# A change to a kernel

A Trainium2 kernel in raw Bass. Each change is traced through the code before it is run; then its result is given, and at the end why.

## The inputs

From the reference program:

~~~python
kernel_name = 'mk_adaln_d1_jaxref_r4_ee35c0'
~~~

The reference program's inputs, by name, type and shape:

~~~text
L0_attn_x: float32 [2, 2048, 256]
L0_attn_Wq: float32 [256, 1024]
L0_attn_Wk: float32 [256, 1024]
L0_attn_Wv: float32 [256, 1024]
L0_attn_Wo: float32 [1024, 256]
L0_ffn_g1: float32 [256]
L0_ffn_g2: float32 [256]
L0_ffn_Wq: float32 [256, 256]
L0_ffn_Wkc: float32 [64, 256]
L0_ffn_Wvc: float32 [64, 256]
L0_ffn_Wo: float32 [256, 256]
L0_ffn_Wr: float32 [8, 256]
L0_ffn_expert_bias: float32 [8]
L0_ffn_sW1: float32 [256, 256]
L0_ffn_sW2: float32 [256, 256]
L0_ffn_sW3: float32 [256, 256]
L0_ffn_eW1: float32 [8, 256, 256]
L0_ffn_eW2: float32 [8, 256, 256]
L0_ffn_eW3: float32 [8, 256, 256]
L0_c: float32 [2, 256]
L0_wmod: float32 [256, 1536]
~~~

## The kernel

This version passes the check below. Parts that the changes do not touch are left out, as marked.

~~~python
from contextlib import ExitStack
import concourse.bass as bass
from concourse import mybir
ALU = mybir.AluOpType
ACT = mybir.ActivationFunctionType
AX = mybir.AxisListType
F32 = mybir.dt.float32
F32R = mybir.dt.float32r
BF16 = mybir.dt.bfloat16
P = 128
D = 256
KD = D // P
NB = 2
SEQ = 2048
TOK = NB * SEQ
CH = 512
CT = CH // P
NC = SEQ // CH
NT = SEQ // P
EPS_LN = 1e-5
EPS_RMS = 1e-6
H1 = 16
DH = 64
WIN = 64
HP = H1 // 2
KW = WIN + P
NEG = -3.0e38
H2 = 4
KT = SEQ // P
# ... lines 30 to 35 stand in the diff
    def __enter__(self):
        return self
    def take(self, name):
        self.taken.append(self.nc.alloc_semaphore(name))
        return self.taken[-1]
    def __exit__(self, *failure):
        if failure[0] is None:
            self.nc.all_engine_barrier()
            self.nc.clear_and_free_semaphores(self.taken)
            self.nc.all_engine_barrier()
def modulation_rows(nc, sems, block_name, ctx, A, rows, bc, plus_one):
    sb = lambda n, s, d: ctx.enter_context(nc.sbuf_tensor(block_name + n, s, d))
    c_raw = sb("c_raw", [P, KD, NB], F32)
    c_silu = sb("c_silu", [P, KD, NB], F32)
    c_wide = sb("c_wide", [P, KD, NB, P], F32)
    wmod = sb("wmod", [P, KD, len(rows), D], F32)
    ps = [ctx.enter_context(nc.psum_tensor(f"{block_name}mod_ps{i}", [P, 512], F32)) for i in range(2)]
    s_in, s_silu, s_wide, s_mm, s_out = (
        sems.take(block_name + n) for n in ("mod_in", "mod_silu", "mod_wide", "mod_mm", "mod_out"))
    def load(sp):
        sp.dma_start(c_raw[:], A["cT"]).then_inc(s_in, 16)
        for j, row in enumerate(rows):
            sp.dma_start(wmod[:, :, j, :], A["wmod"][:, :, row, :]).then_inc(s_in, 16)
    def scalar(act):
        act.wait_ge(s_in, 16 * (1 + len(rows)))
        nc.scalar.activation(c_silu[:], c_raw[:], ACT.Silu).then_inc(s_silu, 1)
    def tensor(pe):
        pe.wait_ge(s_wide, 1)
        n = 0
        for j in range(len(rows)):
            for b in range(NB):
# ... lines 67 to 73 left out
    def vector(dve):
        dve.wait_ge(s_silu, 1)
        nc.vector.tensor_copy(c_wide[:].rearrange("p k b m -> p (k b) m"),
                              c_silu[:].rearrange("p k (b o) -> p (k b) o", o=1).to_broadcast([P, KD * NB, P])
                              ).then_inc(s_wide, 1)
        n = 0
        for j in range(len(rows)):
            for b in range(NB):
# ... lines 82 to 96 left out
def n_of(rows):
    return NB * len(rows)
# ... lines 99 to 105 left out
def windowed_attention(nc, sems, A, x1):
    with ExitStack() as ctx:
# ... lines 108 to 112 left out
        mask = sb("mask", [P, NC, KW], BF16)
        mask0 = sb("mask0", [P, KW], BF16)
        bc = sb("bc", [P, 3, NB, D], F32)
        gate_abs = sb("gate_abs", [P, NB, D], F32)
        with ExitStack() as c2:
            raw = c2.enter_context(nc.sbuf_tensor("wa_raw", [P, KD * 3 * H1 * DH], F32))
            raw_o = c2.enter_context(nc.sbuf_tensor("wa_raw_o", [P, H1 * D], F32))
            sem = lambda n: sems.take("wa0_" + n)
            s_w, s_hi, s_lo, s_id, s_m, s_g = (sem(n) for n in ("w", "hi", "lo", "id", "m", "g"))
            load, mscalar, mtensor, mvector, (s_bc, n_bc) = modulation_rows(
                nc, sems, "wa0_", c2, A, (0, 1, 2), bc, (False, True, False))
# ... lines 124 to 160 left out
            def _(pool):
# ... lines 162 to 167 left out
                nc.gpsimd.affine_select(out=mask[:], in_=mask[:], compare_op=ALU.is_ge, fill=NEG, base=0,
                                        pattern=[[0, NC], [1, KW]], channel_multiplier=-1).then_inc(s_m, 1)
                pool.wait_ge(s_m, 2)
                nc.gpsimd.affine_select(out=mask[:], in_=mask[:], compare_op=ALU.is_ge, fill=NEG, base=WIN,
                                        pattern=[[0, NC], [-1, KW]], channel_multiplier=1).then_inc(s_m, 1)
# ... lines 173 to 176 left out
        xr = sb("xr", [P, CT, D], F32)
# ... lines 178 to 181 left out
        newton = sb("newton", [P, CT], F32)
        hT = [sb(f"hT{s}", [P, KD, CH], F32R) for s in ("hi", "lo")]
        v_st = sb("v_st", [P, CT + 1, H1, P], F32R)
        kk = [sb(f"k{s}", [P, 2, WIN + CH], F32R) for s in ("hi", "lo")]
        k_halo = [sb(f"k_halo{s}", [P, HP, 2, WIN], F32R) for s in ("hi", "lo")]
        q_st = sb("q_st", [P, 2, CH], F32R)
        RING = 6
        prob = sb("prob", [P, RING, 2, 2 * P], F32)
        nmax = sb("nmax", [P, RING, 2], F32)
        rsum = sb("rsum", [P, RING, 2], F32)
        rinv = sb("rinv", [P, RING, 2], F32)
        PTW = (CT + 1) * KW
        pT = [sb(f"pT{s}", [P, 2, PTW], F32R) for s in ("hi", "lo")]
        oT = [sb(f"oT{s}", [P, 2, CH], F32R) for s in ("hi", "lo")]
        b_q, b_k = bank("b_q"), bank("b_k")
        b_s = [bank("b_s0"), bank("b_s1")]
        b_t, b_o = bank("b_t"), bank("b_o")
        b_wo = [bank("b_wo0"), bank("b_wo1")]
        names = ("nwt x xr bn ag var sd rs xn hm h hT hhi hlo vp vhi vlo vhalo s ttr exp rc pn t thi tlo pv ohi olo wo "
                 "pq pk qhi qlo khi klo kdup krest ksave mask res1 res2 out init carrier").split()
        S = {n: sems.take("wa_" + n) for n in names}
        PER = dict(x=16, xr=16, bn=CT, ag=CT, nwt=3, var=1, sd=1, rs=1, xn=CT, hm=CT, h=CT, hT=KD, hhi=KD, hlo=KD,
                   vp=2 * CT, vhi=2 * CT, vlo=2 * CT, vhalo=16, s=HP * CT, ttr=HP * CT, exp=HP * CT, rc=HP * CT,
                   pn=HP * CT, t=HP * CT, thi=HP * CT, tlo=HP * CT, pv=2 * HP, ohi=2 * HP, olo=2 * HP, wo=2 * HP,
                   pq=HP, pk=HP, qhi=HP, qlo=HP, khi=HP, klo=HP, kdup=64 * HP, krest=32 * HP, ksave=32 * HP,
                   mask=1, res1=CT, res2=1, out=16)
        INIT = 8
        block = ctx.enter_context(nc.Block())
        def chunks(eng, body):
            with eng.Fori(0, NB) as b:
# ... lines 212 to 218 stand in the diff
        def pt_places(t):
            halo = 0 if t == 0 else KW * t + P
            own = KW * CT + WIN if t == CT - 1 else KW * (t + 1)
            if own == halo + WIN:
                return [(0, KW, halo)]
            return [(0, WIN, halo), (WIN, KW, own)]
        BLOCK_AT = [0] + [P * j for j in range(CT - 1)] + [CH - KW]
        @block.sync
        def _(sp):
            def body(need, b, c, g):
                def restore(i):
                    for w in range(2):
                        sp.dma_start(kk[w][:, :, 0:WIN].bitcast(F32), k_halo[w][:, i, :, :].bitcast(F32)).then_inc(S["krest"], 16)
                need("hlo", 0)
                need("h", 0)
                need("hT", 0, apart=True)
                sp.dma_start(xa[:], A["x"][:, bass.ds(g * CT, CT), :]).then_inc(S["x"], 16)
                need("out", 0, apart=True)
                sp.dma_start(xr[:], A["x"][:, bass.ds(g * CT, CT), :]).then_inc(S["xr"], 16)
                need("pv", 0)
                sp.dma_start(v_st[WIN:P, 0, :, :].bitcast(F32), v_st[WIN:P, CT, :, :].bitcast(F32)).then_inc(S["vhalo"], 16)
                for i in range(HP):
                    need("s", CT * i)
                    need("ksave", 32 * i)
                    restore(i)
                    need("khi", i + 1)
                    sp.dma_start(kk[0][64:P, 0, WIN:].bitcast(F32), kk[0][0:64, 0, WIN:].bitcast(F32)).then_inc(S["kdup"], 16)
                    sp.dma_start(kk[0][0:64, 1, WIN:].bitcast(F32), kk[0][64:P, 1, WIN:].bitcast(F32)).then_inc(S["kdup"], 16)
                    need("klo", i + 1)
                    sp.dma_start(kk[1][64:P, 0, WIN:].bitcast(F32), kk[1][0:64, 0, WIN:].bitcast(F32)).then_inc(S["kdup"], 16)
                    sp.dma_start(kk[1][0:64, 1, WIN:].bitcast(F32), kk[1][64:P, 1, WIN:].bitcast(F32)).then_inc(S["kdup"], 16)
                    need("kdup", 64 * (i + 1))
                    need("krest", 32 * (i + 1))
                    for w in range(2):
                        sp.dma_start(k_halo[w][:, i, :, :].bitcast(F32), kk[w][:, :, CH:].bitcast(F32)).then_inc(S["ksave"], 16)
                need("res2", 1, apart=True)
# ... lines 255 to 262 stand in the diff
            nc.gpsimd.memset(v_st[0:WIN, 0, :, :].bitcast(F32), 0.0).then_inc(S["init"], 1)
            for w in range(2):
                nc.gpsimd.memset(k_halo[w][:].bitcast(F32), 0.0).then_inc(S["init"], 1)
            nc.gpsimd.memset(prob[:, :, :, 0:WIN], 0.0).then_inc(S["init"], 1)
            nc.gpsimd.memset(mask0[:], 0.0).then_inc(S["init"], 1)
            def body(need, b, c, g):
                for t in range(CT):
                    need("xn", t + 1, apart=True)
                    nc.gpsimd.tensor_tensor(xa[:, t, :], xa[:, t, :], bc[:, 1, bass.ds(b, 1), :].rearrange("p o d -> p (o d)"),
                                            ALU.mult).then_inc(S["hm"], 1)
                    need("hm", t + 1, apart=True)
                    nc.gpsimd.tensor_tensor(xa[:, t, :], xa[:, t, :], bc[:, 0, bass.ds(b, 1), :].rearrange("p o d -> p (o d)"),
                                            ALU.add).then_inc(S["h"], 1)
                for i in range(HP):
                    for t in range(CT):
                        r = (CT * i + t) % RING
                        need("rc", CT * i + t + 1, apart=True)
                        for hd in range(2):
                            p = prob[:, r, hd, WIN:]
                            x = nc.gpsimd.tensor_scalar(p, p, rinv[:, r, hd:hd + 1], 1.0, ALU.mult, ALU.mult)
                        x.then_inc(S["pn"], 1)
            pool.wait_ge(S["init"], INIT)
            chunks(pool, body)
        @block.scalar
        def _(act):
# ... lines 288 to 307 left out
            def k_hi(need, i):
                need("pk", i + 1)
                need("s", CT * i)
                need("ksave", 32 * i)
# ... lines 312 to 317 left out
            def body(need, b, c, g):
# ... lines 319 to 331 left out
                for i in range(HP + 1):
                    now, last = i < HP, i > 0
# ... lines 334 to 344 left out
                    if i + 1 < HP:
# ... lines 346 to 355 left out
        def _(dve):
# ... lines 357 to 394 left out
            def body(need, b, c, g):
# ... lines 396 to 423 left out
                for i in range(HP + 1):
                    now, last = i < HP, i > 0
# ... lines 426 to 434 left out
                        ttr(need, i, 3)
                    if last:
                        t_lo(need, i - 1, 1)
                    if now:
                        recip(need, i, 2)
                    if i + 1 < HP:
                        q_lo(need, i + 1)
                    if now:
                        recip(need, i, 3)
                    if i + 1 < HP:
                        k_lo(need, i + 1)
                    if last:
                        t_lo(need, i - 1, 2)
                        t_lo(need, i - 1, 3)
                        o_lo(need, i - 1, 0)
                        o_lo(need, i - 1, 1)
                need("wo", 2 * HP)
                need("xr", 16)
                for t in range(CT):
                    nc.vector.tensor_tensor(xa[:, t, :], b_wo[t // 2][:, D * (t % 2):D * (t % 2) + D],
                                            bc[:, 2, bass.ds(b, 1), :].rearrange("p o d -> p (o d)"), ALU.mult).then_inc(S["res1"], 1)
                need("res1", CT)
                nc.vector.tensor_tensor(xr[:], xr[:], xa[:], ALU.add).then_inc(S["res2"], 1)
# ... lines 458 to 463 stand in the diff
                    for k in range(KD):
                        x = nc.tensor.matmul(out, wqkv[a][:, k, col0:col0 + P], hT[e][:, k, :],
                                             start=(n == 0 and k == 0), stop=(n == 2 and k == KD - 1))
                return x
            def pq(need, i):
                need("qlo", i)
                project(b_q[:], P * i, need).then_inc(S["pq"], 1)
            def pk(need, i):
                need("klo", i)
                project(b_k[:], H1 * DH + P * i, need).then_inc(S["pk"], 1)
            def scores(need, i, t):
                n = CT * i + t
                if t == 0:
                    need("qlo", i + 1)
                    need("kdup", 64 * (i + 1))
                    need("krest", 32 * (i + 1))
                    need("klo", i + 1)
                need("ttr", n - 1)
                for hd in range(2):
                    for w in range(2):
                        x = nc.tensor.matmul(b_s[t % 2][:, KW * hd:KW * hd + KW], q_st[:, hd, P * t:P * t + P],
                                             kk[w][:, hd, P * t:P * t + KW], start=(w == 0), stop=(w == 1))
                x.then_inc(S["s"], 1)
# ... lines 487 to 504 left out
            def out_proj(need, i, hd, ts):
                need("olo", 2 * i + hd + 1)
                for t in ts:
                    for n, (a, e) in enumerate(SPLIT3):
                        first = i == 0 and hd == 0 and n == 0
                        x = nc.tensor.matmul(b_wo[t // 2][:, D * (t % 2):D * (t % 2) + D], oT[a][:, hd, P * t:P * t + P],
                                             wo[e][:, 2 * i + hd, :], start=(first and t % 2 == 0),
                                             stop=(i == HP - 1 and hd == 1 and n == 2), skip_group_check=True)
                if ts[-1] == CT - 1:
                    x.then_inc(S["wo"], 1)
            def body(need, b, c, g):
# ... lines 516 to 536 left out
                for i in range(HP + 2):
                    now, last, before = i < HP, 0 < i <= HP, i > 1
# ... lines 539 to 551 left out
                    if i + 1 < HP:
# ... lines 553 to 568 left out
def split_weights(nc, sems, name, sources):
    s_w, s_hi, s_lo = (sems.take(f"{name}_{n}") for n in ("raw", "hi", "lo"))
# ... lines 571 to 589 left out
def latent_attention(nc, sems, A, x1, x2):
    with ExitStack() as ctx:
# ... lines 592 to 597 left out
        bc = sb("bc", [P, 2, NB, D], F32)
        g1 = sb("g1", [P, D], F32)
        with ExitStack() as c2:
            raw = lambda n, s: c2.enter_context(nc.sbuf_tensor("la_raw_" + n, s, F32))
            rq, rk, rv, ro = raw("q", [P, KD * H2 * P]), raw("k", [P, KD * P]), raw("v", [P, KD * D]), raw("o", [P, H2 * D])
            s_id = sems.take("la0_id")
            s_g1 = sems.take("la0_g1")
            flat = lambda w: [x[:].rearrange("p a b -> p (a b)") for x in w]
            flat4 = lambda w: [x[:].rearrange("p a b c -> p (a b c)") for x in w]
            load, mscalar, mtensor, mvector, (s_bc, n_bc) = modulation_rows(
                nc, sems, "la0_", c2, A, (3, 4), bc, (False, True))
            wload, wscalar, wvector = split_weights(nc, sems, "la0_w", [
# ... lines 610 to 640 left out
        var = sb("var", [P, CT], F32)
        newton = sb("newton", [P, CT], F32)
        rrms = sb("rrms", [P, CT], F32)
        ms = sb("ms", [P, CT], F32)
        nxT = [sb(f"nxT{s}", [P, KD, CH], F32R) for s in ("hi", "lo")]
        q_st = sb("q_st", [P, H2, SEQ], F32R)
        kk = [sb(f"k{s}", [P, SEQ], F32R) for s in ("hi", "lo")]
        v_st = sb("v_st", [P, KT, P], F32R)
        q_now = sb("q_now", [P, H2, P], F32R)
        prob = sb("prob", [P, H2, SEQ], F32)
        HALF = SEQ // 2
        mx = sb("mx", [P, H2, 2], F32)
        nmax = sb("nmax", [P, H2], F32)
        rsum = sb("rsum", [P, H2, 2], F32)
        rtot = sb("rtot", [P, H2], F32)
        rinv = sb("rinv", [P, H2], F32)
        pT = [sb(f"pT{s}", [P, KT, 2, P], F32R) for s in ("hi", "lo")]
        oT = [sb(f"oT{s}", [P, H2, P], F32R) for s in ("hi", "lo")]
        b_s = ctx.enter_context(nc.psum_tensor("la_b_s", [P, 4, 512], F32))
        b_t = [ctx.enter_context(nc.psum_tensor(f"la_b_t{i}", [P, 512], F32)) for i in range(2)]
        b_o = ctx.enter_context(nc.psum_tensor("la_b_o", [P, 512], F32))
        b_y = ctx.enter_context(nc.psum_tensor("la_b_y", [P, 512], F32))
        PREP = dict(x=16, bn=CT, ag=CT, nwt=3, var=1, sd=1, rs=1, xn=CT, hm=CT, h=CT, keep=1, sq=CT, ms=1, sd2=1, rs2=1, nwt2=3, nr=CT,
                    nx=CT, nT=KD, nhi=KD, nlo=KD, qp=H2, qhi=H2, qlo=H2, kp=1, khi=1, klo=1, vp=2, vhi=2, vlo=2)
        TILE = dict(qn=H2, s=2 * H2, mxp=2 * H2, mxt=H2, nm=H2, exp=2 * H2, rt=H2, rc=H2, pn=H2, t=4 * H2, thi=4 * H2,
                    tlo=4 * H2, pv=2, ohi=2, olo=2, y=1, res=1)
        S = {n: sems.take("la_" + n) for n in [*PREP, *TILE, "carrier"]}
        block = ctx.enter_context(nc.Block())
        def phases(eng, prep, tile, drain):
# ... lines 670 to 687 stand in the diff
                tile(lambda name, n, apart=False: tiles_need(name, n, apart), b, 0, True)
# ... lines 689 to 697 stand in the diff
                drain(lambda name, k, apart=False: tiles_need(name, NT * TILE[name] + k, apart), b)
        @block.sync
        def _(sp):
            def prep(need, b, c):
                need("nT", 0)
                sp.dma_start(xa[:], x1[:, bass.ds((b * NC + c) * CT, CT), :]).then_inc(S["x"], 16)
            phases(sp, prep, lambda *a: None, lambda *a: None)
        @block.gpsimd
        def _(pool):
            def prep(need, b, c):
                for t in range(CT):
                    for j, (was, now) in zip((1, 0), (("xn", "hm"), ("hm", "h"))):
                        need(was, t + 1, apart=True)
                        nc.gpsimd.tensor_tensor(xa[:, t, :], xa[:, t, :], bc[:, j, bass.ds(b, 1), :].rearrange("p o d -> p (o d)"),
                                                ALU.mult if j else ALU.add).then_inc(S[now], 1)
                for t in range(CT):
                    need("nr", t + 1, apart=True)
                    nc.gpsimd.tensor_tensor(xa[:, t, :], xa[:, t, :], g1[:], ALU.mult).then_inc(S["nx"], 1)
            def tile(need, b, n, first):
                for h in range(H2):
                    if first:
                        need("qlo", None, apart=True)
                    need("s", 2 * (h - H2) + 2, apart=True)
                    nc.gpsimd.tensor_copy(q_now[:, h, :], q_st[:, h, bass.ds(n * P, P)]).then_inc(S["qn"], 1)
# ... lines 722 to 783 left out
        def _(dve):
            def lo(out, psum, hi):
                return nc.vector.tensor_tensor(out, psum, hi.bitcast(F32), ALU.subtract)
            def prep(need, b, c):
# ... lines 788 to 803 left out
                nc.vector.tensor_copy(x2[:, bass.ds((b * NC + c) * CT, CT), :], xa[:]).then_inc(S["keep"], 1)
# ... lines 805 to 852 left out
                need("ohi", pair + 1)
                lo(oT[1][:, 2 * k:2 * k + 2, :], b_o[:, 0:2 * P].rearrange("p (h n) -> p h n", h=2),
                   oT[0][:, 2 * k:2 * k + 2, :]).then_inc(S["olo"], 1)
            def add_y(need, b, n):
                need("y", 0)
                at = x2[:, bass.ds(b * NT + n, 1), :].rearrange("p o d -> p (o d)")
                nc.vector.tensor_tensor(at, b_y[:, 0:D], at, ALU.add).then_inc(S["res"], 1)
            def tile(need, b, n, first):
                for m in range(H2):
                    maxes(need, m, m)
                    if m % 2 == 0 and not first:
                        o_lo(need, (m - 4) // 2, ((m - 4) // 2) % 2)
                    if m >= 2 or not first:
                        t_lo(need, m - 2, (m - 2) % H2)
                    sums(need, m, m)
                    if m == 3 and not first:
                        add_y(need, b, n - 1)
            def drain(need, b):
                for m in range(H2):
                    if m % 2 == 0:
                        o_lo(need, (m - 4) // 2, ((m - 4) // 2) % 2)
                    if m < 2:
                        t_lo(need, m - 2, (m - 2) % H2)
                add_y(need, b, NT - 1)
# ... lines 877 to 882 stand in the diff
                        x = nc.tensor.matmul(out, left(a, k), right(e, k), start=(n == 0 and k == 0),
                                             stop=(n == 2 and k == KD - 1), skip_group_check=True)
                return x
            def prep(need, b, c):
                need("olo", 0)
                need("tlo", 0)
                need("vlo", 0)
                need("klo", 0)
                for k in range(KD):
                    need("nx", CT)
                    for t in range(CT):
                        x = nc.tensor.transpose(b_t[k][:, P * t:P * t + P], xa[:, t, P * k:P * k + P], ident[:])
                    x.then_inc(S["nT"], 1)
                need("nlo", KD)
                need("exp", 0)
                need("qlo", 0)
                for h in range(H2):
                    product(b_s[:, h, :], lambda a, k: wq[a][:, k, h, :], lambda e, k: nxT[e][:, k, :]).then_inc(S["qp"], 1)
                product(b_t[0][:], lambda a, k: wk[a][:, k, :], lambda e, k: nxT[e][:, k, :]).then_inc(S["kp"], 1)
                for j in range(2):
                    for i in range(2):
                        t = 2 * j + i
                        for n, (a, e) in enumerate(SPLIT3):
                            for k in range(KD):
# ... lines 907 to 965 left out
def experts(nc, sems, A, x1, x2, out):
    NX = NE + 1
    NG = TOK // CH
    TT = TOK // P
    with ExitStack() as ctx:
        sb = lambda n, s, d: ctx.enter_context(nc.sbuf_tensor("ex_" + n, s, d))
        bc = sb("bc", [P, 1, NB, D], F32)
        gate_size = sb("gate_size", [P, NB, D], F32)
# ... lines 974 to 978 left out
        with ExitStack() as c2:
            raw = c2.enter_context(nc.sbuf_tensor("ex_raw", [P, KD * P], F32))
            s_id, s_in, s_g, s_rank = (sems.take("ex0_" + n) for n in ("id", "in", "g", "rank"))
            load, mscalar, mtensor, mvector, (s_bc, n_bc) = modulation_rows(nc, sems, "ex0_", c2, A, (5,), bc, (False,))
            wload, wscalar, wvector = split_weights(nc, sems, "ex0_w", [
# ... lines 984 to 1007 left out
                make_ident(nc, pool, ident, s_id)
                for e in range(NE):
                    nc.gpsimd.memset(rank[:, e:e + 1], float(NE - e)).then_inc(s_rank, 1)
                pool.wait_ge(s_rank, NE)
                pool.wait_ge(s_id, 2)
        xfT = [sb(f"xfT{s}", [P, KD, TOK], F32R) for s in ("hi", "lo")]
        comb = sb("comb", [P, TT, NX], F32)
        with ExitStack() as c2:
            sb2 = lambda n, s, d: c2.enter_context(nc.sbuf_tensor("ro_" + n, s, d))
            xa = sb2("xa", [P, CT, D], F32)
            square = sb2("square", [P, D], F32)
            ss = sb2("ss", [P, CT], F32)
            ms = sb2("ms", [P, CT], F32)
            rrms = sb2("rrms", [P, CT], F32)
            newton = sb2("newton", [P, CT], F32)
            lgT = sb2("lgT", [P, CH], F32)
            lg = sb2("lg", [P, TT, NE], F32)
            lg2 = sb2("lg2", [P, TT, NE], F32)
            pick = [sb2(f"pick{i}", [P, TT, NE], F32) for i in range(2)]
            top = [sb2(f"top{i}", [P, TT], F32) for i in range(6)]
            b_x = [c2.enter_context(nc.psum_tensor(f"ro_b_x{i}", [P, 512], F32)) for i in range(2)]
            b_l = c2.enter_context(nc.psum_tensor("ro_b_l", [P, 512], F32))
            b_r = c2.enter_context(nc.psum_tensor("ro_b_r", [P, 512], F32))
            PER = dict(sq=CT, ms=1, sd=1, rs=1, nwt=3, nr=CT, nx=CT, xT=KD, xhi=KD, xlo=KD, lg=1, lgc=1, lt=1, lb=1)
            S = {n: sems.take("ro_" + n) for n in [*PER, "carrier", "one"]}
            s_step = sems.take("ro_step")
            s_exp = sems.take("ro_exp")
            block = c2.enter_context(nc.Block())
# ... lines 1036 to 1042 stand in the diff
            wide = lambda a: a.rearrange("p (t o) -> p t o", o=1).to_broadcast([P, TT, NE])
            @block.scalar
            def _(act):
                def body(need, g):
                    need("ms", 0)
                    for t in range(CT):
                        if t:
                            need("sq", t)
                        at = x2[:, bass.ds(g * CT + t, 1), :].rearrange("p o d -> p (o d)")
                        nc.scalar.activation(square[:], at, ACT.Square, accum_out=ss[:, t:t + 1]).then_inc(S["sq"], 1)
                    need("ms", 1)
                    nc.scalar.activation(rrms[:], ms[:], ACT.Sqrt).then_inc(S["sd"], 1)
                    for k in range(KD):
                        need("xT", k + 1)
                        nc.scalar.copy(xfT[0][:, k, bass.ds(g * CH, CH)], b_x[k][:]).then_inc(S["xhi"], 1)
                    need("lg", 1)
                    need("lt", 0)
                    nc.scalar.copy(lgT[:], b_l[:]).then_inc(S["lgc"], 1)
                chunks(act, body)
                for j in range(2):
                    act.wait_ge(s_step, (2, 17)[j])
                    a = (lg2[:].rearrange("p t e -> p (t e)"), top[2][:])[j]
                    nc.scalar.activation(a, a, ACT.Exp).then_inc(s_exp, 1)
            @block.gpsimd
            def _(pool):
                nc.gpsimd.memset(comb[:, :, NE:NX], 1.0).then_inc(S["one"], 1)
# ... lines 1069 to 1074 left out
            @block.vector
            def _(dve):
                def body(need, g):
                    need("sq", CT)
                    nc.vector.tensor_scalar(ms[:], ss[:], 1.0 / D, EPS_RMS, ALU.mult, ALU.add).then_inc(S["ms"], 1)
                    need("sd", 1)
                    nc.vector.reciprocal(rrms[:], rrms[:]).then_inc(S["rs"], 1)
                    need("rs", 1)
                    newton_rsqrt(nc, dve, rrms[:], ms[:], newton[:], lambda k: need("nwt", k), S["nwt"])
                    need("xT", 0)
                    for t in range(CT):
                        at = x2[:, bass.ds(g * CT + t, 1), :].rearrange("p o d -> p (o d)")
                        nc.vector.tensor_scalar(xa[:, t, :], at, rrms[:, t:t + 1], None, ALU.mult).then_inc(S["nr"], 1)
                    for k in range(KD):
                        need("xhi", k + 1)
                        nc.vector.tensor_tensor(xfT[1][:, k, bass.ds(g * CH, CH)], b_x[k][:],
                                                xfT[0][:, k, bass.ds(g * CH, CH)].bitcast(F32), ALU.subtract).then_inc(S["xlo"], 1)
                    need("lt", 1)
                    nc.vector.tensor_tensor(lg[:, bass.ds(g * CT, CT), :], b_r[:].rearrange("p (t n) -> p t n", t=CT)[:, :, 0:NE],
                                            bias[:].rearrange("p (o e) -> p o e", o=1).to_broadcast([P, CT, NE]),
                                            ALU.add).then_inc(S["lb"], 1)
                chunks(dve, body)
                at = [0]
                def step(x):
# ... lines 1099 to 1105 stand in the diff
                dve.wait_ge(s_exp, 1)
                step(v.tensor_reduce(top[0][:], lg2[:], AX.X, ALU.add))
                step(v.reciprocal(top[0][:], top[0][:]))
                step(v.tensor_tensor(lg[:], lg2[:], wide(top[0][:]), ALU.mult))
                for i in range(2):
                    step(v.tensor_reduce(top[i][:], lg[:], AX.X, ALU.max))
                    step(v.tensor_tensor(pick[i][:], lg[:], wide(top[i][:]), ALU.is_equal))
                    step(v.tensor_tensor(pick[i][:], pick[i][:],
                                         rank[:].rearrange("p (o e) -> p o e", o=1).to_broadcast([P, TT, NE]), ALU.mult))
                    step(v.tensor_reduce(top[4][:], pick[i][:], AX.X, ALU.max))
                    step(v.tensor_tensor(pick[i][:], pick[i][:], wide(top[4][:]), ALU.is_equal))
                    if i == 0:
                        step(v.scalar_tensor_tensor(out=lg[:], in0=pick[0][:], scalar=-4.0, in1=lg[:], op0=ALU.mult, op1=ALU.add))
                step(v.tensor_tensor(top[2][:], top[1][:], top[0][:], ALU.subtract))
                assert at[0] == 17, at
                dve.wait_ge(s_exp, 2)
                step(v.tensor_scalar(top[3][:], top[2][:], 1.0, None, ALU.add))
                step(v.reciprocal(top[3][:], top[3][:]))
                step(v.tensor_tensor(top[2][:], top[2][:], top[3][:], ALU.mult))
                for i in range(2):
                    step(v.tensor_tensor(pick[i][:], pick[i][:], wide(top[3 - i][:]), ALU.mult))
# ... lines 1127 to 1132 stand in the diff
                    for k in range(KD):
                        for t in range(CT):
                            x = nc.tensor.transpose(b_x[k][:, P * t:P * t + P], xa[:, t, P * k:P * k + P], ident[:])
                        x.then_inc(S["xT"], 1)
                    need("xlo", KD)
                    need("lgc", 0)
                    for n, (a, e) in enumerate(SPLIT3):
                        for k in range(KD):
                            x = nc.tensor.matmul(b_l[:], wr[a][:, k, :], xfT[e][:, k, bass.ds(g * CH, CH)],
                                                 start=(n == 0 and k == 0), stop=(n == 2 and k == KD - 1))
                    x.then_inc(S["lg"], 1)
                    need("lgc", 1)
                    need("lb", 0)
                    for t in range(CT):
                        x = nc.tensor.transpose(b_r[:, P * t:P * t + P], lgT[:, P * t:P * t + P], ident[:])
                    x.then_inc(S["lt"], 1)
                chunks(pe, body)
        raw = sb("raw_w", [P, 3 * KD, FF], F32)
        w13 = [[sb(f"w13_{i}{s}", [P, 2 * KD, FF], F32R) for s in ("hi", "lo")] for i in range(2)]
        w2 = [[sb(f"w2_{i}{s}", [P, KF, D], F32R) for s in ("hi", "lo")] for i in range(2)]
        act_f = sb("act_f", [P, KF, CH], F32)
        hid = sb("hid", [P, KF, CH], F32)
        hT = [[sb(f"hT_{i}{s}", [P, KF, CH], F32R) for s in ("hi", "lo")] for i in range(2)]
        x_res = sb("x_res", [P, CT, D], F32)
        b_g = [ctx.enter_context(nc.psum_tensor(f"ex_b_g{i}", [P, 512], F32)) for i in range(KF)]
        b_u = [ctx.enter_context(nc.psum_tensor(f"ex_b_u{i}", [P, 512], F32)) for i in range(KF)]
        b_y = [ctx.enter_context(nc.psum_tensor(f"ex_b_y{i}", [P, 512], F32)) for i in range(4)]
        STEP = dict(g=KF, u=KF, sil=KF, hm=KF, hhi=KF, hlo=KF, y=CT, acc=CT)
        LOAD = dict(w=16, whi=2, wlo=2)
        LAST = dict(xr=16, fg=CT, fa=1, out=16)
        S = {n: sems.take("ex_" + n) for n in [*STEP, *LOAD, *LAST, "carrier"]}
        block = ctx.enter_context(nc.Block())
        def run(eng, load, begin, step, last):
            def needs(order, s):
                def need(name, n, apart=False):
# ... lines 1168 to 1174 stand in the diff
            def expert(order, w, number, before, following):
                begin(needs(order, order * NG))
                step(needs(order, order * NG), w, number, 0, 0)
                if before is not None:
                    last(needs(order, order * NG), 1 - w, before, NG - 1, 1)
                step(needs(order, order * NG + 1), w, number, 1, 1)
                last(needs(order, order * NG + 1), w, number, 0, 0)
                load(needs(order + 1, order * NG + 2), 1 - w, following)
                with eng.Fori(1, NG // 2) as gg:
                    for par in range(2):
                        g = 2 * gg + par
                        step(needs(order, order * NG + g), w, number, g, par)
                        last(needs(order, order * NG + g), w, number, g - 1, 1 - par)
            load(needs(0, 0), 1, NE)
            expert(0, 1, NE, None, 0)
            expert(1, 0, 0, NE, 1)
            expert(2, 1, 1, 0, 2)
            with eng.Fori(1, NE // 2) as pair:
                expert(1 + 2 * pair, 0, 2 * pair, 2 * pair - 1, 2 * pair + 1)
                expert(2 + 2 * pair, 1, 2 * pair + 1, 2 * pair, 2 * pair + 2)
            last(needs(NX, NX * NG), 1, NE - 1, NG - 1, 1)
        nothing = lambda *a: None
        @block.sync
        def _(sp):
            def load(need, w, which):
                need("whi", 0)
                need("wlo", 0)
# ... lines 1202 to 1215 stand in the diff
                need("w", 16)
                need("y", -2 * CT)
                nc.scalar.copy(w13[w][0][:], raw[:, 0:2 * KD, :]).then_inc(S["whi"], 1)
                nc.scalar.copy(w2[w][0][:], raw[:, 2 * KD:3 * KD, :]).then_inc(S["whi"], 1)
            def step(need, w, number, g, par):
                for f in range(KF):
                    need("g", f + 1)
                    need("hm", 0)
                    nc.scalar.activation(act_f[:, f, :], b_g[f][:], ACT.Silu).then_inc(S["sil"], 1)
                need("y", -CT)
                for f in range(KF):
                    need("hm", f + 1)
                    nc.scalar.copy(hT[par][0][:, f, :], hid[:, f, :]).then_inc(S["hhi"], 1)
            run(act, load, nothing, step, nothing)
        @block.gpsimd
        def _(pool):
            def step(need, w, number, g, par):
                for f in range(KF):
                    need("hhi", f + 1, apart=True)
                    nc.gpsimd.tensor_tensor(hT[par][1][:, f, :], hid[:, f, :], hT[par][0][:, f, :].bitcast(F32),
                                            ALU.subtract).then_inc(S["hlo"], 1)
            run(pool, nothing, nothing, step, nothing)
        @block.vector
        def _(dve):
            def load(need, w, which):
                need("whi", 1)
                nc.vector.tensor_tensor(w13[w][1][:], raw[:, 0:2 * KD, :], w13[w][0][:].bitcast(F32), ALU.subtract).then_inc(S["wlo"], 1)
                need("whi", 2)
                nc.vector.tensor_tensor(w2[w][1][:], raw[:, 2 * KD:3 * KD, :], w2[w][0][:].bitcast(F32), ALU.subtract).then_inc(S["wlo"], 1)
            def step(need, w, number, g, par):
                for f in range(KF):
                    need("u", f + 1)
                    need("sil", f + 1)
                    need("hlo", 0)
                    nc.vector.tensor_tensor(hid[:, f, :], b_u[f][:], act_f[:, f, :], ALU.mult).then_inc(S["hm"], 1)
            def last(need, w, number, g, par):
                for t in range(CT):
                    need("y", t + 1 - CT)
                    at = x2[:, bass.ds(g * CT + t, 1), :].rearrange("p o d -> p (o d)")
                    c = comb[:, bass.ds(g * CT + t, 1), bass.ds(number, 1)].rearrange("p o n -> p (o n)")
                    nc.vector.scalar_tensor_tensor(out=at, in0=b_y[t][:, 0:D], scalar=c, in1=at, op0=ALU.mult,
                                                   op1=ALU.add).then_inc(S["acc"], 1)
            run(dve, load, nothing, step, last)
# ... lines 1259 to 1274 stand in the diff
                for f in range(KF):
                    for bank, m, free in ((b_g[f], 0, "sil"), (b_u[f], 1, "hm")):
                        need(free, 0)
                        for n, (a, e) in enumerate(SPLIT3):
                            for k in range(KD):
                                x = nc.tensor.matmul(bank[:], w13[w][a][:, KD * m + k, P * f:P * f + P],
                                                     xfT[e][:, k, bass.ds(g * CH, CH)],
                                                     start=(n == 0 and k == 0), stop=(n == 2 and k == KD - 1))
                        x.then_inc(S["gu"[m]], 1)
            def last(need, w, number, g, par):
                need("hlo", 0)
                for t in range(CT):
                    need("acc", -CT)
                    for n, (a, e) in enumerate(SPLIT3):
                        for k in range(KF):
                            x = nc.tensor.matmul(b_y[t][:, 0:D], hT[par][a][:, k, P * t:P * t + P], w2[w][e][:, k, :],
                                                 start=(n == 0 and k == 0), stop=(n == 2 and k == KF - 1))
                    x.then_inc(S["y"], 1)
            run(pe, nothing, begin, step, last)
def lay_out(I):
    import numpy as np
    a = lambda n: np.asarray(I["L0_" + n])
    kp = lambda w: np.ascontiguousarray(w.reshape(-1, P, w.shape[-1]).transpose(1, 0, 2))
# ... lines 1298 to 1318 left out
def program(nc, x, arrays, out):
# ... lines 1320 to 1323 left out
    with PhaseSemaphores(nc) as sems:
        windowed_attention(nc, sems, A, x1)
    with nc.sbuf_tensor("x2_resident", [P, TOK // P, D], F32) as x2:
        with PhaseSemaphores(nc) as sems:
            latent_attention(nc, sems, A, x1, x2)
        with PhaseSemaphores(nc) as sems:
            experts(nc, sems, A, x1, x2, by_tile(out))
def kernel(**inputs):
# ... lines 1332 to 1339 left out
    out = nc.dram_tensor("out_x", (NB, SEQ, D), F32, kind="ExternalOutput").ap()
    program(nc, aps.pop("x"), aps, out)
    return run_bass_kernel_spmd(nc, [arrays], core_ids=[0]).results[0]["out_x"]
~~~

## The check

Each version is built for the chip and then run in the instruction-level simulator with its race detector on. The run must end, and the outputs must be finite and agree with the reference within bounds. A version can fail by a data race, a semaphore race, a deadlock, NaN or inf, wrong values, a read of memory that it has not written, or a refusal by the build. The simulator fills memory that was never written with NaN and refuses most reads of bytes that still belong to an earlier tile.

## Change 1, to the kernel above

~~~diff
--- before.py
+++ after.py
@@ -30,6 +30,10 @@
 NE = 8
 FF = 256
 KF = FF // P
+START = 1
+def begin_counts(eng, sems):
+    for s in sems:
+        eng.sem_inc(s, START)
 class PhaseSemaphores:
     def __init__(self, nc):
         self.nc, self.taken = nc, []
@@ -212,7 +216,7 @@
                 with eng.Fori(0, NC) as c:
                     g = b * NC + c
                     def need(name, n, apart=False):
-                        eng.wait_ge(S[name], g * PER[name] + max(n, 0))
+                        eng.wait_ge(S[name], START + g * PER[name] + max(n, 0))
                         if apart or eng is nc.sync:
                             eng.sem_inc(S["carrier"], 1)
                     body(need, b, c, g)
@@ -255,8 +259,8 @@
                 sp.dma_start(x1[:, bass.ds(g * CT, CT), :], xr[:]).then_inc(S["out"], 16)
             sp.wait_ge(S["init"], INIT)
             chunks(sp, body)
-            sp.wait_ge(S["out"], 16 * NB * NC)
-            sp.wait_ge(S["ksave"], 32 * HP * NB * NC)
+            sp.wait_ge(S["out"], START + 16 * NB * NC)
+            sp.wait_ge(S["ksave"], START + 32 * HP * NB * NC)
         @block.gpsimd
         def _(pool):
             nc.gpsimd.memset(v_st[:, CT, :, :].bitcast(F32), 0.0).then_inc(S["init"], 1)
@@ -458,6 +462,7 @@
             chunks(dve, body)
         @block.tensor
         def _(pe):
+            begin_counts(pe, [S[n] for n in PER])
             SPLIT3 = ((0, 0), (0, 1), (1, 0))
             def project(out, col0, need):
                 for n, (a, e) in enumerate(SPLIT3):
@@ -670,18 +675,18 @@
             with eng.Fori(0, NB) as b:
                 def tiles_need(name, n, apart=False):
                     if name in PREP:
-                        eng.wait_ge(S[name], b * (NC * PREP[name]) + (NC * PREP[name] if n is None else max(n, 0)))
+                        eng.wait_ge(S[name], START + b * (NC * PREP[name]) + (NC * PREP[name] if n is None else max(n, 0)))
                     else:
-                        eng.wait_ge(S[name], b * (NT * TILE[name]) + max(n, 0))
+                        eng.wait_ge(S[name], START + b * (NT * TILE[name]) + max(n, 0))
                     if apart or eng is nc.sync:
                         eng.sem_inc(S["carrier"], 1)
                 with eng.Fori(0, NC) as c:
                     def need(name, n, apart=False):
                         g = b * NC + c
                         if name in PREP:
-                            eng.wait_ge(S[name], g * PREP[name] + max(n, 0))
+                            eng.wait_ge(S[name], START + g * PREP[name] + max(n, 0))
                         else:
-                            eng.wait_ge(S[name], b * (NT * TILE[name]))
+                            eng.wait_ge(S[name], START + b * (NT * TILE[name]))
                         if apart or eng is nc.sync:
                             eng.sem_inc(S["carrier"], 1)
                     prep(need, b, c)
@@ -689,9 +694,9 @@
                 with eng.Fori(1, NT) as n:
                     def later(name, k, apart=False):
                         if name in PREP:
-                            eng.wait_ge(S[name], (b + 1) * (NC * PREP[name]))
+                            eng.wait_ge(S[name], START + (b + 1) * (NC * PREP[name]))
                         else:
-                            eng.wait_ge(S[name], (b * NT + n) * TILE[name] + k)
+                            eng.wait_ge(S[name], START + (b * NT + n) * TILE[name] + k)
                         if apart or eng is nc.sync:
                             eng.sem_inc(S["carrier"], 1)
                     tile(later, b, n, False)
@@ -877,6 +882,7 @@
             phases(dve, prep, tile, drain)
         @block.tensor
         def _(pe):
+            begin_counts(pe, [S[n] for n in (*PREP, *TILE)])
             def product(out, left, right):
                 for n, (a, e) in enumerate(SPLIT3):
                     for k in range(KD):
@@ -1036,7 +1042,7 @@
             def chunks(eng, body):
                 with eng.Fori(0, NG) as g:
                     def need(name, n, apart=False):
-                        eng.wait_ge(S[name], g * PER[name] + max(n, 0))
+                        eng.wait_ge(S[name], START + g * PER[name] + max(n, 0))
                         if apart:
                             eng.sem_inc(S["carrier"], 1)
                     body(need, g)
@@ -1099,7 +1105,7 @@
                     at[0] += 1
                     x.then_inc(s_step, 1)
                     dve.wait_ge(s_step, at[0])
-                dve.wait_ge(S["lb"], NG)
+                dve.wait_ge(S["lb"], START + NG)
                 v = nc.vector
                 step(v.tensor_reduce(top[0][:], lg[:], AX.X, ALU.max))
                 step(v.tensor_tensor(lg2[:], lg[:], wide(top[0][:]), ALU.subtract))
@@ -1127,6 +1133,7 @@
                 step(v.tensor_tensor(comb[:, :, 0:NE], pick[0][:], pick[1][:], ALU.add))
             @block.tensor
             def _(pe):
+                begin_counts(pe, [S[n] for n in PER])
                 def body(need, g):
                     need("nx", CT)
                     need("xlo", 0)
@@ -1168,7 +1175,7 @@
                     value = s * STEP[name] + n if name in STEP else order * LOAD[name] + n
                     if isinstance(value, int) and value <= 0:
                         return
-                    eng.wait_ge(S[name], value)
+                    eng.wait_ge(S[name], START + value)
                     if apart or eng is nc.sync:
                         eng.sem_inc(S["carrier"], 1)
                 return need
@@ -1202,14 +1209,14 @@
                 sp.dma_start(raw[:], A["experts"][:, bass.ds(which, 1), :, :].rearrange("p o k n -> p (o k) n")).then_inc(S["w"], 16)
             run(sp, load, nothing, nothing, nothing)
             with sp.Fori(0, NG) as g:
-                sp.wait_ge(S["out"], g * 16)
+                sp.wait_ge(S["out"], START + g * 16)
                 sp.sem_inc(S["carrier"], 1)
                 sp.dma_start(x_res[:], x1[:, bass.ds(g * CT, CT), :]).then_inc(S["xr"], 16)
-                sp.wait_ge(S["fa"], g + 1)
+                sp.wait_ge(S["fa"], START + g + 1)
                 sp.sem_inc(S["carrier"], 1)
                 sp.dma_start(out[:, bass.ds(g * CT, CT), :], x_res[:]).then_inc(S["out"], 16)
-            sp.wait_ge(S["out"], NG * 16)
-            sp.wait_ge(S["w"], 16 * (NX + 1))
+            sp.wait_ge(S["out"], START + NG * 16)
+            sp.wait_ge(S["w"], START + 16 * (NX + 1))
         @block.scalar
         def _(act):
             def load(need, w, which):
@@ -1259,16 +1266,17 @@
             with dve.Fori(0, NB) as b:
                 with dve.Fori(0, NG // NB) as c:
                     g = b * (NG // NB) + c
-                    dve.wait_ge(S["xr"], (g + 1) * 16)
-                    dve.wait_ge(S["acc"], NX * NG * CT)
+                    dve.wait_ge(S["xr"], START + (g + 1) * 16)
+                    dve.wait_ge(S["acc"], START + NX * NG * CT)
                     for t in range(CT):
                         at = x2[:, bass.ds(g * CT + t, 1), :].rearrange("p o d -> p (o d)")
                         nc.vector.tensor_tensor(at, at, bc[:, 0, bass.ds(b, 1), :].rearrange("p o d -> p (o d)"),
                                                 ALU.mult).then_inc(S["fg"], 1)
-                    dve.wait_ge(S["fg"], (g + 1) * CT)
+                    dve.wait_ge(S["fg"], START + (g + 1) * CT)
                     nc.vector.tensor_tensor(x_res[:], x_res[:], x2[:, bass.ds(g * CT, CT), :], ALU.add).then_inc(S["fa"], 1)
         @block.tensor
         def _(pe):
+            begin_counts(pe, [S[n] for n in (*STEP, *LOAD, *LAST)])
             def begin(need):
                 need("wlo", 2)
             def step(need, w, number, g, par):
~~~

### Trace

1. The diff, in order.
   - `START = 1` and `begin_counts(eng, sems)` are new: one `sem_inc(s, 1)` per listed semaphore.
   - Windowed `need`, and the final sync waits on `out` and `ksave`, gain `START`.
   - Windowed PE calls `begin_counts` over `PER`.
   - Latent `tiles_need`, `need` and `later` gain `START`; PE counts over `PREP` and `TILE`.
   - Router `need` and the wait on `lb` gain `START`; PE counts over `PER`.
   - Experts `need` waits for `START + value`, but still returns early for an int `value <= 0`.
   - The final sync waits and the final vector waits on `xr`, `acc` and `fg` gain `START`; PE counts over `STEP`, `LOAD`, `LAST`.
   - No buffer, bank, shape or operand changes.

2. Totals. Each listed semaphore gets one extra unit and each printed wait asks for one more. In windowed attention, `x` at g=0 is 16 (DMA) + 1 (PE) = 17, and `need("x", 16)` would ask for 17. At g=7, `ksave` ends at 32·8·8+1 = 2049, and the final wait asks for 2049. In the router, `lb` ends at 8+1, which `START + NG` matches. In the last phase, `w` ends at 16·10+1 = 161 and its wait is 161. `carrier`, `one`, `init`, `s_step` and `s_exp` are neither raised nor shifted. No total falls short.

3. Can PE be blocked before its increments? `begin_counts` is the first statement of each PE body and contains no wait. Other engines blocked at `>= 1` are released by it, so no cycle appears.

4. A harder question is whether PE's unit is ordered with the real producers. If it is not, a wait for 1+n can be met either by PE plus n units or by n+1 producer units.

5. Windowed. Sync first does `need("hlo", 0)`, `need("h", 0)`, `need("hT", 0)`, each now `>= 1`. PE raises in `PER` order: x, xr, bn, ag, nwt, var, sd, rs, xn, hm, h, hT, hhi, hlo, and so on. The x DMA therefore follows PE's raise of `hlo`, hence those of everything up to it. The normalisation chain that starts from x is ordered behind them. `xr` is loaded after `need("out", 0)`, and `out` is the last name in `PER`, so all raises precede it. `vhalo` follows `need("pv", 0)`, also later in the list. Projections come from PE itself, after its counts. This phase holds on the printed lines.

6. Latent. Sync waits `need("nT", 0)`, now `>= 1`. In `PREP`, all of x, bn, ag, nwt, var, sd, rs, xn, hm, h, keep, sq, ms, sd2, rs2, nwt2, nr and nx precede nT. Their producers run after the x DMA. The later names depend on PE's transposes. For middle tile n=8 at b=0, `s` asks 1+8·8+k, shifted alike. Ordered.

7. Router. ACT starts with `need("ms", 0)` → `ms >= 1`; PE raised `sq` before `ms`, so the `sq` units are ordered. ACT's `sd` unit follows only `ms >= 2`, while PE raises `sd` after `ms`, so those two are unordered. Is a wait ambiguous? DVE asks `sd >= 2`; ACT gives only one unit before the next `ms` unit, which DVE issues after this wait. Both units are necessary. `rs` is the same: DVE gives one unit and asks for 2. DVE's `need("xT", 0)` puts the `nr` units after PE's raises through xT, and `nx` inherits that. No wait here has two ways to be met.

8. Experts, first load. Sync's `load(needs(0, 0), 1, NE)` calls `need("whi", 0)` and `need("wlo", 0)`. Value is 0·2+0 = 0, so `if isinstance(value, int) and value <= 0: return` skips both. The DMA raises `w` without following PE. ACT asks `w >= 17`: 16 from the DMA plus 1 from PE, both necessary because the second load waits for `whi >= 3`. Thus ACT is ordered after PE's raise of `w`, but `LOAD` order is w, whi, wlo: PE's raise of `whi` is a later instruction.

9. ACT then calls `need("y", -2 * CT)`, value -8, skipped. It issues the copy to `w13[w][0]` with `whi` +1 and the copy to `w2[w][0]` with `whi` +1, with no wait between. DVE calls `need("whi", 1)`, value 1, so it waits for `whi >= 2`. Two sets meet it: {PE's unit, ACT's first copy}, or {ACT's first copy, ACT's second copy} with PE's raise still to come. Nothing printed orders PE's `whi` raise before ACT's copies, or before that wait.

10. Does this damage data? ScalarE's queue is strict FIFO, as the Trainium skill's tensor-engine page says of ACT, and both sets contain the first copy. DVE reads `w13[w][0]` only after it, so values stay right. The next wait, `need("whi", 2)` → 3, needs all three units. The fault is in the identity of the increments, not in the bytes: a wait on a semaphore raised by two unsynchronised engines, with more than one satisfying set.

11. Does a line elsewhere in the phase close it? PE's first wait is `begin`'s `need("wlo", 2)` → `wlo >= 3`, which comes after its own raises and orders nothing for ACT or DVE. DVE's `wlo` units follow DVE's waits: the first follows the ambiguous `whi >= 2`, the second `whi >= 3`. PE's `wlo` raise is unordered with both, yet `wlo >= 3` needs all three. Later `whi` waits, `>= 4` for order 1, come after sync saw `whi >= 3`, so they are unambiguous.

12. Remaining experts names: `g`, `u`, `y` come from PE, and `sil`, `hm`, `hhi`, `hlo`, `acc` follow them. `xr` follows `out >= 1`, the last raise. `fg` and `fa` follow `acc`. The hidden waits of other phases are not judged.

13. Weighing. Data order, totals and progress hold on the printed lines. What remains is DVE's `whi >= 2` in the first expert load, which unordered increments from PE and ACT can meet in two ways, where the early return removed the zero wait that protects earlier phases. PE's early raise would usually land long before the weight DMA, so a detector judging only the actual timing could accept it. One judging by ordering should report it. The forecast is a semaphore race on `ex_whi`.

Verdict before the run: it fails with a semaphore race (chance of passing: 27 in 100).

### Result

The version failed with a semaphore race.

~~~text
SemaphoreRace: DVE (I-6561) waits for semaphore $139 ex_whi >= 2, which can be met by PE (I-8035) (incremented it to 1), Activation (I-5749) (incremented it to 2) and also by Activation (I-5749) (incremented it to 2), Activation (I-5750) (incremented it to 3): on hardware the wait may pass after either.
~~~

## Trying a fix

Step 9 found this: `ex_whi >= 2` is DVE's `need("whi", 1)`, I-8035 is PE's `sem_inc`, and I-5749 and I-5750 are ACT's two copies. The skipped zero waits of step 8 must hold sync's first `w` load behind PE's `whi` and `wlo` raises.

~~~diff
--- before.py
+++ after.py
@@ -1174,5 +1174,5 @@
                 def need(name, n, apart=False):
                     value = s * STEP[name] + n if name in STEP else order * LOAD[name] + n
-                    if isinstance(value, int) and value <= 0:
+                    if isinstance(value, int) and value < 0:
                         return
                     eng.wait_ge(S[name], START + value)
~~~

Sync now waits for `whi >= 1` and `wlo >= 1` before the first `w` DMA, so ACT's copies and DVE's subtractions follow PE's raises, and `whi >= 2` has one satisfying set. Other zero values now wait for 1, which PE's opening increments supply without any wait. Negative values stay skipped and totals stay equal. The remaining risk is an unordered raise in a left-out part that the first message hid. Chance of passing: 88 in 100.

The patched version passed the check.

The pass confirms that the early return was the opening and that the message does not return. The patch, which was not run on a chip, cures the fault for the check and keeps the change whole. It adds slightly more order than that race needs: by the printed lines sync's wait on `whi` would be enough, and sync now waits for PE's raise of `wlo` too. No other helper with such an early return shows in the code.

## Why change 1 failed

The deciding rule is that an increment left out of a wait's count, where it could help meet the wait in place of one that was counted, must be ordered after the wait, or after the increments that were counted. ACT's second copy was ordered after neither DVE's wait nor PE's raise. Before the change the semaphore started at 0 and ACT alone raised it, in queue order, so dropping a zero wait cost nothing.

The chip's data is likely safe (not run): both reported sets contain the only copy that the following DVE instruction reads. The message says that hardware may pass after either set; that is true, but here it exposes no bytes.

On a chip. Only the checker objects to this; by the code and the pages no harm to the result on a chip follows (not run).

The trace in hindsight. Steps 8 and 9 decided it, and they hold. The totals recount correctly: 2049 for `ksave`, 9 for `lb`, 161 for `w`, and 3 for `whi` after the first load. The result settles the doubt in step 13 about whether the detector judges by possible order or only by the timing that occurred: it reported the second set although PE had incremented first. Steps 5 and 6 rest partly on left-out producer lines for the normalisation chain. The patched version leaves the increments of those phases as they were and passes, so the run bears them out.

To carry over. When an initial count is moved into increments by one engine, check for each semaphore that its real producers are ordered after that engine's raise, or that no wait on it can be met without that raise (as with `sd` in step 7), and look for helpers that skip a zero-valued wait. Total counts that match do not show this.
